# A change to a kernel

A Trainium2 kernel in raw Bass. Each change is traced through the code before it is run; then its result is given, and at the end why.

## The inputs

The reference program's inputs, by name, type and shape:

~~~text
x: float32 [8, 128, 512]
ctx_4096: float32 [8, 128, 512]
mask_BxSxS2_bk0: bool [8, 128, 128]
L0_attn_Wqkv: float32 [512, 384]
L0_attn_bqkv: float32 [384]
L0_attn_Wo: float32 [128, 512]
L0_attn_bo: float32 [512]
L0_xattn_position_bias: float32 [32, 128, 128]
L0_xattn_ln_weight: float32 [512]
L0_xattn_w_q: float32 [4096, 512]
L0_xattn_w_k: float32 [4096, 512]
L0_xattn_w_v: float32 [4096, 512]
L0_xattn_w_out: float32 [512, 4096]
L0_ffn_base_W: float32 [512, 512]
L0_ffn_router_W: float32 [8, 512]
L0_ffn_lora_A: float32 [8, 512, 16]
L0_ffn_lora_B: float32 [8, 16, 512]
~~~

## The kernel

This version passes the check below. Parts that the changes do not touch are left out, as marked.

~~~python
from contextlib import ExitStack
import concourse.bass as bass
from concourse import mybir
ALU = mybir.AluOpType
ACT = mybir.ActivationFunctionType
AX = mybir.AxisListType
F32 = mybir.dt.float32
F32R = mybir.dt.float32r
P = 128
B = 8
C = 512
KC = C // P
T = B * P
HEADS = 32
PAIR = 2
GROUPS = HEADS // PAIR
HALF = B // 2
BANK = 512
NE, NR = 8, 16
ROUTED = 256
QKV_COLS, OUT_COLS = slice(0, KC * 3 * P), slice(KC * 3 * P, KC * 3 * P + C)
PIECE = PAIR * C
QKA, WV, WO, QKB = range(4)
EPS = 1e-5
MASKED = -1e30
SCORE_SCALE = float(P) ** -0.5
LORA_SCALE = 32 / 16
def decoder_kernel(nc, x, ctx_t, mask, w_qkv, b_qkv, w_o, b_o, ln_w, pos_bias, weights, w_base, w_routed, w_lora_b, out):
    with ExitStack() as ctx:
        def sb(name, shape, dt=F32):
            return ctx.enter_context(nc.sbuf_tensor(name, shape, dt))
        def sem(name):
            return ctx.enter_context(nc.semaphore(name))
        acc = sb("acc", [P, B, C])
        rows = sb("rows", [P, B, C])
        xt = [sb("xt_hi", [P, KC, T], F32R), sb("xt_lo", [P, KC, T], F32R)]
        ct = [sb("ct_hi", [P, KC, T], F32R), sb("ct_lo", [P, KC, T], F32R)]
# ... lines 38 to 42 left out
        kt = sb("kt", [P, T])
        v = sb("v", [P, B, PAIR * P])
        probs = sb("probs", [P, B, P])
        probs_t = sb("probs_t", [P, B, P])
        bias = sb("bias", [P, PAIR, P])
        bias_mask = sb("bias_mask", [P, B, P])
        mask_add = sb("mask_add", [P, B, P])
        mask_raw = sb("mask_raw", [P, B, P], mask.dtype)
        has_key = sb("has_key", [P, B])
        b_o_rows = probs_t[:, 0:C // P, :].rearrange("p b n -> p (b n)")
        b_qkv_cols = sb("b_qkv_cols", [P, 3])
        ln_w_cols = sb("ln_w_cols", [P, KC])
        ident = sb("ident", [P, P])
        earlier = sb("earlier", [P, NE, NE])
        minus_half = sb("minus_half", [P, 2, HALF])
        stats = sb("stats", [P, B, 6])
        mean_var = sb("mean_var", [P, B, 2])
        spread = sb("spread", [P, 2, B])
        rstd = sb("rstd", [P, 2, B])
        rstd_rms = sb("rstd_rms", [P, B])
# ... lines 63 to 65 left out
        shift = sb("shift", [P, B])
# ... lines 67 to 80 left out
        ffn_cols = KC * C + KC * ROUTED + C
        ffn_raw = rows[:, :, :].rearrange("p b n -> p (b n)")[:, 0:ffn_cols]
        ffn = [t[:, :, :].rearrange("p c n -> p (c n)") for t in ct]
        base_s = [t[:, 0:KC * C].rearrange("p (c n) -> p c n", c=KC) for t in ffn]
        routed_s = [t[:, KC * C:KC * (C + ROUTED)].rearrange("p (c n) -> p c n", c=KC) for t in ffn]
        lora_b_s = [t[:, KC * (C + ROUTED):ffn_cols] for t in ffn]
        bank = [ctx.enter_context(nc.psum_tensor(f"bank{i}", [P, BANK], F32)) for i in range(8)]
        QK, SC, TO, VO = bank[0:2], bank[2:4], bank[4:6], bank[6:8]
        ROWS_T = SC + TO
        OWN_OUT = VO + SC + QK + SC
        LAST_OUT = (SC + VO + QK) + SC
        x_loaded = [sem(f"x_loaded{b}") for b in range(B)]
        raw_loaded = [sem(f"raw_loaded{p}") for p in range(4)]
        raw_qkv_loaded = sem("raw_qkv_loaded")
        raw_o_loaded = sem("raw_o_loaded")
        small_loaded = sem("small_loaded")
        mask_loaded = sem("mask_loaded")
        bias_loaded = sem("bias_loaded")
        ffn_loaded = sem("ffn_loaded")
# ... lines 100 to 107 left out
        rstd_ready = sem("rstd_ready")
        norm_step = sem("norm_step")
        residual_added = sem("residual_added")
        rows_ready = sem("rows_ready")
# ... lines 112 to 127 left out
        values_copied = sem("values_copied")
        bo_added = sem("bo_added")
        mask_step = sem("mask_step")
        mask_ready = sem("mask_ready")
        bias_mask_ready = sem("bias_mask_ready")
        qk_done = sem("qk_done")
        qk_copied = sem("qk_copied")
        v_done = sem("v_done")
# ... lines 136 to 143 left out
        probs_turned = sem("probs_turned")
        probs_t0_copied = sem("probs_t0_copied")
# ... lines 146 to 149 left out
        out_done = sem("out_done")
        out_added = sem("out_added")
# ... lines 152 to 161 left out
        def half(i):
            return slice(HALF * i, HALF * (i + 1))
        def cols(i, n=P):
            return slice(n * i, n * (i + 1))
        def tiles(bank_ap):
            return bank_ap[:, :].rearrange("p (b n) -> p b n", b=HALF)
        block = ctx.enter_context(nc.Block())
        @block.sync
        def _(sp):
            for b in range(HALF):
                sp.dma_start(acc[:, b, :], x[:, b, :]).then_inc(x_loaded[b], 16)
            sp.dma_start(raw_a[:, QKV_COLS], w_qkv).then_inc(raw_qkv_loaded, 16)
            for b in range(HALF, B):
                sp.dma_start(acc[:, b, :], x[:, b, :]).then_inc(x_loaded[b], 16)
            sp.dma_start(raw_a[:, OUT_COLS], w_o).then_inc(raw_o_loaded, 16)
            sp.dma_start(b_qkv_cols[:, :], b_qkv).then_inc(small_loaded, 16)
            sp.dma_start(ln_w_cols[:, :], ln_w).then_inc(small_loaded, 16)
            sp.dma_start(b_o_rows, b_o.partition_broadcast(P)).then_inc(small_loaded, 16)
            for c in range(KC):
                sp.dma_start(raw[:, c, :], ctx_t[:, c, :]).then_inc(raw_loaded[c], 16)
            sp.dma_start(mask_raw[:, :, :], mask).then_inc(mask_loaded, 16)
            sp.dma_start(bias[:, :, :], pos_bias[0]).then_inc(bias_loaded, 16)
            def load(piece, g):
                sp.dma_start(raw[:, piece, :], weights[g, piece]).then_inc(raw_loaded[piece], 16)
            for piece in range(4):
                sp.wait_ge(ct_lo_ready, piece + 1)
                load(piece, 0)
            for piece in (QKA, WV):
                sp.wait_ge(w_lo_ready[piece], 1)
                load(piece, 1)
            def refill(g, last=False):
                sp.wait_ge(w_lo_ready[QKB], g + 1)
                load(QKB, g + 1)
                sp.wait_ge(bias_mask_ready, PAIR * g + PAIR)
                sp.dma_start(bias[:, :, :], pos_bias[g + 1]).then_inc(bias_loaded, 16)
                if not last:
                    for piece in (QKA, WV):
                        sp.wait_ge(w_lo_ready[piece], g + 2)
                        load(piece, g + 2)
                sp.wait_ge(w_lo_ready[WO], g + 1)
                load(WO, g + 1)
# ... lines 203 to 206 left out
            for src, width in ((w_base, KC * C), (w_routed, KC * ROUTED), (w_lora_b, C)):
                sp.dma_start(ffn_raw[:, n:n + width], src).then_inc(ffn_loaded, 16)
                n += width
            for b in range(B):
                sp.wait_ge(result_ready, b + 1)
                sp.dma_start(out[:, b, :], acc[:, b, :]).then_inc(stored, 16)
            sp.wait_ge(stored, 16 * B)
        @block.gpsimd
        def _(pool):
            step = [0]
            def chained(ins):
                step[0] += 1
                ins.then_inc(const_step, 1)
                pool.wait_ge(const_step, step[0])
# ... lines 221 to 228 left out
            def rstd_chained(ins):
                rstd_steps[0] += 1
                ins.then_inc(rstd_step, 1)
                pool.wait_ge(rstd_step, rstd_steps[0])
            def root(layer, i):
                h, n = half(i), 2 if layer == 1 else 1
                pool.wait_ge(spread_ready, 2 * layer + i + 1)
                ins = pool.tensor_tensor(rstd[:, 0:n, h], spread[:, 0:n, h], minus_half[:, 0:n, :], ALU.pow)
                if layer == 1:
                    rstd_chained(ins)
                    ins = pool.tensor_tensor(rstd_rms[:, h], rstd[:, 0, h], rstd[:, 1, h], ALU.mult)
                if layer:
                    scale = rstd_rms if layer == 1 else rstd[:, 0, :]
                    rstd_chained(ins)
                    ins = pool.tensor_tensor(shift[:, h], neg_mean[:, h], scale[:, h], ALU.mult)
                ins.then_inc(rstd_ready, 1)
            root(0, 0)
            root(0, 1)
# ... lines 247 to 249 left out
            for c in range(KC):
                pool.wait_ge(ct_hi_ready, c + 1)
                pool.tensor_tensor(ct[1][:, c, :], raw[:, c, :], ct[0][:, c, :].bitcast(F32),
                                   ALU.subtract).then_inc(ct_lo_ready, 1)
            pool.wait_ge(mask_ready, 1)
            root(1, 0)
            root(1, 1)
            def add_mask(g):
                pool.wait_ge(bias_loaded, 16 * (g + 1))
                for j in range(PAIR):
                    pool.wait_ge(scores_biased, 2 * (PAIR * g + j + 1))
                    pool.tensor_tensor(bias_mask[:, :, :], mask_add[:, :, :],
                                       bias[:, j, :].unsqueeze(1).to_broadcast([P, B, P]),
                                       ALU.add).then_inc(bias_mask_ready, 1)
            with pool.Fori(0, GROUPS) as g:
                add_mask(g)
# ... lines 266 to 271 left out
        def _(pe):
            def three_pass(out_ap, pairs, start=True, stop=True):
                n = len(pairs) * 3
                k = 0
                for lhs, rhs in pairs:
                    for a, b in ((0, 0), (0, 1), (1, 0)):
                        ins = pe.matmul(out_ap, lhs[a], rhs[b], start=start and k == 0, stop=stop and k == n - 1)
                        k += 1
                return ins
            def turn_rows(layer, i):
                if i == 0 and layer:
                    pe.wait_ge(out_added, (0, B, B * (GROUPS + 1))[layer])
                pe.wait_ge(rows_ready, 2 * layer + i + 1)
                for c in range(KC):
                    n = KC * i + c
                    if n >= len(ROWS_T):
                        pe.wait_ge(xt_lo_ready, 2 * KC * layer + n - len(ROWS_T) + 1)
                    for t in range(HALF):
                        ins = pe.transpose(ROWS_T[n % len(ROWS_T)][:, cols(t)],
                                           rows[:, HALF * i + t, cols(c)], ident[:, :])
                    ins.then_inc(rows_t_done, 1)
            def scores(s, i):
                for t in range(HALF):
                    b = HALF * i + t
                    ins = pe.matmul(SC[i][:, cols(t)], qt[:, cols(b)], kt[:, cols(b)], start=True, stop=True)
                ins.then_inc(scores_done, 1)
            def turn_probs(s, halves=(0, 1), banks=TO):
                for i in halves:
                    pe.wait_ge(probs_ready, 2 * s + i + 1)
                    for t in range(HALF):
                        ins = pe.transpose(banks[i][:, cols(t)], probs[:, HALF * i + t, :], ident[:, :])
                    ins.then_inc(probs_turned, 1)
            def weigh_values(s, values, halves=(0, 1)):
                for i in halves:
                    pe.wait_ge((probs_t0_copied, probs_t1_copied)[i], s + 1)
                    for t in range(HALF):
                        b = HALF * i + t
                        ins = pe.matmul(TO[i][:, cols(t)], values(b), probs_t[:, b, :], start=True, stop=True)
                    ins.then_inc(pv_done, 1)
            def project_qk(g, j, parts=(0, 1), done=0):
                piece = (QKA, QKB)[j]
                pe.wait_ge(w_lo_ready[piece], g + 1)
                for part in parts:
                    src = (xt, ct)[part]
                    for i in range(2):
                        if done + i >= 2 or j or not isinstance(g, int) or g:
                            pe.wait_ge(qk_copied, 4 * (PAIR * g + j) + done + i - 1)
                        three_pass(QK[i][:, :],
                                   [([s[:, piece, cols(KC * part + c)] for s in w],
                                     [s[:, c, cols(i, BANK)] for s in src])
                                    for c in range(KC)]).then_inc(qk_done, 1)
                    done += 2
            def project_v(g, first):
                pe.wait_ge(w_lo_ready[WV], g + 1)
                for b in range(B):
                    if b >= 2:
                        pe.wait_ge(v_copied, B * g + b - 1)
                    else:
                        pe.wait_ge(out_added, b + 1 if first else B * g)
                    three_pass(VO[b % 2][:, 0:PAIR * P],
                               [([s[:, c, cols(b)] for s in ct], [s[:, WV, cols(c, PAIR * P)] for s in w])
                                for c in range(KC)]).then_inc(v_done, 1)
            def project_out(g, v_before):
                pe.wait_ge(w_lo_ready[WO], g + 1)
                pe.wait_ge(ot_lo_ready, 2 + 2 * PAIR * (g + 1))
                for b in range(B):
                    if b >= 2:
                        pe.wait_ge(out_added, B * (g + 1) + b - 1)
                    else:
                        pe.wait_ge(v_copied, v_before)
                    three_pass(VO[b % 2][:, :],
                               [([s[:, cols(j * B + b)] for s in ot], [s[:, WO, cols(j, C)] for s in w])
                                for j in range(PAIR)]).then_inc(out_done, 1)
            def head_scores(h):
                pe.wait_ge(qk_copied, 4 * h + 4)
                for i in range(2):
                    pe.wait_ge(scores_biased, 2 * h + i + 1)
                    scores(h + 1, i)
            def turn_head_probs(h):
                pe.wait_ge(ot_lo_ready, 2 * (h + 1))
                turn_probs(h + 1)
            def weigh_head_values(g, j):
                pe.wait_ge(v_copied, B * (g + 1))
                weigh_values(PAIR * g + j + 1, lambda b: v[:, b, cols(j)])
            def group(g, last=False):
                project_qk(g, 0)
                turn_head_probs(PAIR * g - 1)
                head_scores(PAIR * g)
                weigh_head_values(g - 1, 1)
                project_v(g, False)
                turn_head_probs(PAIR * g)
                if last:
                    project_qk(g, 1)
                    head_scores(PAIR * g + 1)
                    weigh_head_values(g, 0)
                    project_out(g - 1, B * (g + 1))
                else:
                    project_out(g - 1, B * (g + 1))
                    project_qk(g, 1)
                    weigh_head_values(g, 0)
                    head_scores(PAIR * g + 1)
            def last_out():
                g = GROUPS - 1
                def part(b, j):
                    return three_pass(LAST_OUT[b][:, :],
                                      [([s[:, cols(j * B + b)] for s in ot], [s[:, WO, cols(j, C)] for s in w])],
                                      start=(j == 0), stop=(j == 1))
                pe.wait_ge(qk_copied, 4 * HEADS)
                turn_probs(HEADS, banks=QK)
                pe.wait_ge(w_lo_ready[WO], GROUPS)
                pe.wait_ge(ot_lo_ready, 2 * HEADS)
                pe.wait_ge(scores_biased, 2 * HEADS + 2)
                part(0, 0)
                part(1, 0)
                pe.wait_ge(out_added, B * GROUPS)
                part(2, 0)
                part(3, 0)
# ... lines 389 to 392 left out
                for b in range(B):
                    if b >= 6:
                        pe.wait_ge(out_added, B * GROUPS + b - 6 + 1)
                        part(b, 0)
                    part(b, 1).then_inc(out_done, 1)
            def follow_rows(out_ap, lhs, layer, i):
                for c in range(KC):
                    pe.wait_ge(xt_lo_ready, 2 * KC * layer + KC * i + c + 1)
                    ins = three_pass(out_ap, [(lhs(c), [s[:, c, cols(i, BANK)] for s in xt])],
                                     start=(c == 0), stop=(c == KC - 1))
                return ins
            def project_qkv(i, parts=(0, 1, 2)):
                for part in parts:
                    n = 3 * i + part
                    if n >= 2:
                        pe.wait_ge(qkv_copied, n - 1)
                    follow_rows(QK[n % 2][:, :], lambda c: [s[:, c, cols(part)] for s in w_qkv_s],
                                0, i).then_inc(qkv_done, 1)
            def turn_values(i):
                pe.wait_ge(qkv_copied, 3 * (i + 1))
                for t in range(HALF):
                    ins = pe.transpose(VO[i][:, cols(t)], vt_a[:, cols(HALF * i + t)], ident[:, :])
                ins.then_inc(values_turned, 1)
            def own_values(i):
                pe.wait_ge(values_copied, i + 1)
                weigh_values(0, lambda b: vt_tiles[:, cols(b)], (i,))
            def own_out(i):
                pe.wait_ge(ot_lo_ready, i + 1)
                pe.wait_ge(w_o_lo_ready, 1)
                for b in range(HALF * i, HALF * (i + 1)):
                    if 4 <= b < 6:
                        pe.wait_ge(qk_copied, b - 4 + 1)
                    elif b >= 6:
                        pe.wait_ge(out_added, b - HALF + 1)
                    three_pass(OWN_OUT[b][:, :], [([s[:, cols(b)] for s in ot], w_o_s)]).then_inc(out_done, 1)
            pe.wait_ge(ident_ready, 1)
            turn_rows(0, 0)
            pe.wait_ge(w_qkv_lo_ready, 1)
            project_qkv(0)
            turn_rows(0, 1)
            turn_values(0)
            project_qkv(1, (0,))
            pe.wait_ge(xt_lo_ready, 2 * KC)
            scores(0, 0)
            project_qkv(1, (1, 2))
            pe.wait_ge(qkv_copied, 5)
            scores(0, 1)
            turn_values(1)
            turn_probs(0, (0,))
            pe.wait_ge(ct_lo_ready, KC)
            pe.wait_ge(qkv_copied, 6)
            project_qk(0, 0, (1,))
            own_values(0)
            turn_probs(0, (1,))
            own_out(0)
            own_values(1)
            own_out(1)
            project_v(0, True)
            turn_rows(1, 0)
            turn_rows(1, 1)
            for i in range(2):
                pe.wait_ge(qk_copied, i + 1)
                follow_rows(QK[i][:, :], lambda c: [s[:, QKA, cols(c)] for s in w], 1, i).then_inc(qk_done, 1)
            head_scores(0)
            project_qk(0, 1)
            turn_head_probs(0)
            weigh_head_values(0, 0)
            head_scores(1)
            with pe.Fori(1, GROUPS - 1) as g:
                group(g)
            group(GROUPS - 1, last=True)
            last_out()
            base_banks = QK + SC
            def routed(i):
                pe.wait_ge(xt_lo_ready, 2 * KC * 2 + KC * (i + 1))
                for t in range(HALF):
                    b = HALF * i + t
                    three_pass(VO[t // 2][:, cols(t % 2, ROUTED)],
                               [([s[:, c, cols(b)] for s in xt], [s[:, c, :] for s in routed_s])
                                for c in range(KC)]).then_inc(routed_done, 1)
            def base(i, some):
                for t in some:
                    b = HALF * i + t
                    if i:
                        pe.wait_ge(result_ready, t + 1)
                    elif t >= len(QK):
                        pe.wait_ge(xt_lo_ready, 2 * KC * 3)
                    three_pass(base_banks[t][:, :],
                               [([s[:, c, cols(b)] for s in xt], [s[:, c, :] for s in base_s])
                                for c in range(KC)], stop=False)
            def turn_mids(i):
                pe.wait_ge(mid_ready, i + 1)
                for t in range(HALF):
                    ins = pe.transpose(TO[i][:, cols(t)], probs[:, HALF * i + t, :], ident[:, :])
                ins.then_inc(mid_turned, 1)
            def lora(i):
                pe.wait_ge(mid_lo_ready, i + 1)
                for t in range(HALF):
                    b = HALF * i + t
                    three_pass(base_banks[t][:, :], [([s[:, cols(b)] for s in ot], lora_b_s)],
                               start=False).then_inc(ffn_done, 1)
            turn_rows(2, 0)
            pe.wait_ge(ffn_lo_ready, 1)
# ... lines 496 to 506 left out
        @block.scalar
        def _(act):
            def split_rows(layer, i):
                for c in range(KC):
                    n = KC * i + c
                    act.wait_ge(rows_t_done, 2 * KC * layer + n + 1)
                    to, of = xt[0][:, c, cols(i, BANK)], ROWS_T[n % len(ROWS_T)][:, :]
                    scale = ln_w_cols[:, c:c + 1] if layer == 1 else 1.0
                    act.activation(to, of, ACT.Copy, scale=scale).then_inc(xt_hi_ready, 1)
            def normalise(layer, i):
                act.wait_ge(rstd_ready, 2 * layer + i + 1)
                for b in range(HALF * i, HALF * (i + 1)):
                    scale = rstd_rms[:, b:b + 1] if layer == 1 else rstd[:, 0, b:b + 1]
                    ins = act.activation(rows[:, b, :], acc[:, b, :], ACT.Identity, scale=scale, bias=shift[:, b:b + 1])
                ins.then_inc(rows_ready, 1)
            def exponentials(s, i):
                act.wait_ge(max_ready, 2 * s + i + 1)
                for t in range(HALF):
                    b = HALF * i + t
                    ins = act.activation(probs[:, b, :], probs[:, b, :], ACT.Exp, bias=neg_max[:, b:b + 1],
                                         accum_out=sums[:, b:b + 1])
                ins.then_inc(exp_done, 1)
            def copy_probs_t(s, banks=TO):
                act.wait_ge(probs_turned, 2 * s + 1)
                act.copy(probs_t[:, half(0), :], tiles(banks[0])).then_inc(probs_t0_copied, 1)
            def split_out(s, j, halves=(0, 1)):
                for i in halves:
                    act.wait_ge(pv_done, 2 * s + i + 1)
                    act.copy(ot[0][:, cols(2 * j + i, BANK)], TO[i][:, :]).then_inc(ot_hi_ready, 1)
            def split_weights(piece, g):
                act.wait_ge(raw_loaded[piece], 16 * (g + 2))
                act.copy(w[0][:, piece, :], raw[:, piece, :]).then_inc(w_hi_ready[piece], 1)
            def copy_qk(g, j, k, done=None):
                n = 4 * (PAIR * g + j) + (k if done is None else done)
                act.wait_ge(qk_done, n + 1)
                act.copy((qt, kt)[k // 2][:, cols(k % 2, BANK)], QK[k % 2][:, :]).then_inc(qk_copied, 1)
            def copy_v(g, b):
                act.wait_ge(v_done, B * g + b + 1)
                act.copy(v[:, b, :], VO[b % 2][:, 0:PAIR * P]).then_inc(v_copied, 1)
            def group(g, last=False):
                exponentials(PAIR * g, 0)
                copy_qk(g, 0, 0)
                exponentials(PAIR * g, 1)
                copy_qk(g, 0, 1)
                act.wait_ge(qk_done, 8 * g)
                split_weights(QKB, g)
                copy_qk(g, 0, 2)
                copy_qk(g, 0, 3)
                copy_probs_t(PAIR * g)
                split_out(PAIR * g, 1)
                copy_v(g, 0)
                exponentials(PAIR * g + 1, 0)
                copy_v(g, 1)
                copy_v(g, 2)
                exponentials(PAIR * g + 1, 1)
                for b in range(3, B):
                    copy_v(g, b)
                copy_probs_t(PAIR * g + 1)
                if not last:
                    act.wait_ge(qk_done, 8 * g + 4)
                    split_weights(QKA, g + 1)
                    act.wait_ge(v_done, B * (g + 1))
                    split_weights(WV, g + 1)
                if last:
                    for k in range(4):
                        copy_qk(g, 1, k)
                    exponentials(HEADS, 0)
                    exponentials(HEADS, 1)
                    act.wait_ge(ffn_loaded, 48)
                    act.copy(ffn[0][:, 0:ffn_cols], ffn_raw[:, :]).then_inc(ffn_hi_ready, 1)
                act.wait_ge(out_done, B * (g + 1))
                split_weights(WO, g)
                if not last:
                    for k in range(4):
                        copy_qk(g, 1, k)
                split_out(PAIR * g + 1, 0)
            def copy_qkv(i, part):
                act.wait_ge(qkv_done, 3 * i + part + 1)
                act.activation((qt, kt, vt_a)[part][:, cols(i, BANK)], QK[(3 * i + part) % 2][:, :], ACT.Identity,
                               bias=b_qkv_cols[:, part:part + 1]).then_inc(qkv_copied, 1)
            def split_context(c):
                act.wait_ge(raw_loaded[c], 16)
                act.copy(ct[0][:, c, :], raw[:, c, :]).then_inc(ct_hi_ready, 1)
            act.wait_ge(raw_qkv_loaded, 16)
            act.copy(ot[0][:, QKV_COLS], raw_a[:, QKV_COLS]).then_inc(w_qkv_hi_ready, 1)
            split_rows(0, 0)
            act.wait_ge(raw_o_loaded, 16)
            act.copy(ot[0][:, OUT_COLS], raw_a[:, OUT_COLS]).then_inc(w_o_hi_ready, 1)
            act.wait_ge(small_loaded, 48)
            copy_qkv(0, 0)
            split_context(0)
            copy_qkv(0, 1)
            split_context(1)
            copy_qkv(0, 2)
            split_rows(0, 1)
            split_context(2)
            exponentials(0, 0)
            copy_qkv(1, 0)
            split_context(3)
            copy_qkv(1, 1)
            split_weights(QKA, 0)
            copy_qkv(1, 2)
            copy_probs_t(0)
            exponentials(0, 1)
            copy_qk(0, 0, 2, 0)
            split_weights(WV, 0)
            copy_qk(0, 0, 3, 1)
            split_out(0, 0)
            copy_v(0, 0)
            copy_v(0, 1)
            normalise(1, 0)
            for b in range(2, B):
                copy_v(0, b)
            split_rows(1, 0)
            normalise(1, 1)
            split_rows(1, 1)
            split_weights(QKB, 0)
            copy_qk(0, 0, 0, 2)
            copy_qk(0, 0, 1, 3)
            exponentials(1, 0)
            exponentials(1, 1)
            for k in range(4):
                copy_qk(0, 1, k)
            copy_probs_t(1)
            split_out(1, 0)
            act.wait_ge(qk_done, 4)
            split_weights(QKA, 1)
            act.wait_ge(v_done, B)
            split_weights(WV, 1)
            act.wait_ge(out_done, B)
            split_weights(WO, 0)
            with act.Fori(1, GROUPS - 1) as g:
                group(g)
            group(GROUPS - 1, last=True)
            copy_probs_t(HEADS, QK)
            split_out(HEADS, 1)
            act.wait_ge(ffn_lo_ready, 1)
            normalise(2, 0)
            split_rows(2, 0)
            normalise(2, 1)
            split_rows(2, 1)
            for i in range(2):
                act.wait_ge(logits_ready, i + 1)
                act.activation(gates[:, half(i), :], logits[:, half(i), :], ACT.Exp).then_inc(gates_exp, 1)
                act.wait_ge(mid_turned, i + 1)
                act.copy(ot[0][:, cols(i, BANK)], TO[i][:, :]).then_inc(mid_hi_ready, 1)
        @block.vector
        def _(dve):
            def add_out(n, b, banks=None):
                dve.wait_ge(out_done, B * n + b + 1)
                dve.tensor_tensor(acc[:, b, :], (banks or VO * HALF)[b][:, :], acc[:, b, :], ALU.add).then_inc(out_added, 1)
            def row_stats(layer, b):
                if layer == 0:
                    dve.wait_ge(x_loaded[b], 16)
                else:
                    dve.wait_ge(out_added, (0, 0, B * GROUPS)[layer] + b + 1)
                dve.bn_stats(stats[:, b, :], acc[:, b, :]).then_inc(stats_step, 1)
            spread_steps = [0]
            def spread_chained(ins):
                spread_steps[0] += 1
                ins.then_inc(spread_step, 1)
                dve.wait_ge(spread_step, spread_steps[0])
            def spreads(layer, i):
                h = half(i)
                var = mean_var[:, h, 1]
                dve.wait_ge(stats_step, B * layer + HALF * (i + 1))
                for b in range(HALF * i, HALF * (i + 1)):
                    ins = dve.bn_aggr(mean_var[:, b, :], stats[:, b, :])
                spread_chained(ins)
                dve.tensor_scalar(neg_mean[:, h], mean_var[:, h, 0], -1.0, None, ALU.mult)
                ins = dve.tensor_scalar(spread[:, 0, h], var, EPS, None, ALU.add)
                if layer == 1:
                    spread_chained(ins)
                    spread_chained(dve.reciprocal(spread[:, 1, h], spread[:, 0, h]))
                    spread_chained(dve.tensor_tensor(spread[:, 1, h], spread[:, 1, h], var, ALU.mult))
                    ins = dve.tensor_scalar(spread[:, 1, h], spread[:, 1, h], EPS, None, ALU.add)
                ins.then_inc(spread_ready, 1)
            def normalise(i):
                dve.wait_ge(rstd_ready, i + 1)
                for b in range(HALF * i, HALF * (i + 1)):
                    ins = dve.tensor_scalar(rows[:, b, :], acc[:, b, :], mean_var[:, b, 0:1], rstd[:, 0, b:b + 1],
                                            ALU.subtract, ALU.mult)
                ins.then_inc(rows_ready, 1)
            def add_normalised(i):
                h = half(i)
                dve.wait_ge(rstd_ready, 2 + i + 1)
                dve.tensor_scalar(gain[:, h], rstd[:, 0, h], 1.0, None, ALU.add)
                dve.tensor_tensor(offset[:, h], neg_mean[:, h], rstd[:, 0, h], ALU.mult).then_inc(norm_step, 1)
                dve.wait_ge(norm_step, i + 1)
                dve.wait_ge(rows_ready, 2 + i + 1)
                for b in range(HALF * i, HALF * (i + 1)):
                    ins = dve.tensor_scalar(acc[:, b, :], acc[:, b, :], gain[:, b:b + 1], offset[:, b:b + 1],
                                            ALU.mult, ALU.add)
                ins.then_inc(residual_added, 1)
            def split_rows(layer, i):
                for c in range(KC):
                    n = KC * i + c
                    dve.wait_ge(xt_hi_ready, 2 * KC * layer + n + 1)
                    of, hi = ROWS_T[n % len(ROWS_T)][:, :], xt[0][:, c, cols(i, BANK)].bitcast(F32)
                    to = xt[1][:, c, cols(i, BANK)]
                    if layer == 1:
                        ins = dve.scalar_tensor_tensor(out=to, in0=of, scalar=ln_w_cols[:, c:c + 1], in1=hi,
                                                       op0=ALU.mult, op1=ALU.subtract)
                    else:
                        ins = dve.tensor_tensor(to, of, hi, ALU.subtract)
                    ins.then_inc(xt_lo_ready, 1)
            def take_scores(s, i, add=True):
                dve.wait_ge(scores_done, 2 * s + i + 1)
                if add:
                    if i == 0:
                        dve.wait_ge(bias_mask_ready, s)
                    ins = dve.tensor_tensor(probs[:, half(i), :], tiles(SC[i]), bias_mask[:, half(i), :], ALU.add)
                else:
                    ins = dve.tensor_scalar(probs[:, half(i), :], tiles(SC[i]), SCORE_SCALE, None, ALU.mult)
                ins.then_inc(scores_biased, 1)
            def maxima(s, i):
                dve.wait_ge(scores_biased, 2 * s + i + 1)
                dve.tensor_reduce(neg_max[:, half(i)], probs[:, half(i), :], AX.X, ALU.max,
                                  negate=True).then_inc(max_ready, 1)
            def normalise_probs(s, i, masked=True):
                dve.wait_ge(exp_done, 2 * s + i + 1)
                dve.reciprocal(inv[:, half(i)], sums[:, half(i)]).then_inc(inv_ready, 1)
                dve.wait_ge(inv_ready, 2 * s + i + 1)
                scale = inv
                if masked:
                    dve.tensor_tensor(row_scale[:, half(i)], inv[:, half(i)], has_key[:, half(i)],
                                      ALU.mult).then_inc(scale_ready, 1)
                    dve.wait_ge(scale_ready, 2 * s - 2 + i + 1)
                    scale = row_scale
                dve.tensor_tensor(probs[:, half(i), :], probs[:, half(i), :],
                                  scale[:, half(i)].unsqueeze(2).to_broadcast([P, HALF, P]),
                                  ALU.mult).then_inc(probs_ready, 1)
            def copy_probs_t(s, banks=TO):
                dve.wait_ge(probs_turned, 2 * s + 2)
                dve.tensor_copy(probs_t[:, half(1), :], tiles(banks[1])).then_inc(probs_t1_copied, 1)
            def split_out(s, j, halves=(0, 1)):
                for i in halves:
                    dve.wait_ge(ot_hi_ready, 2 * s + i + 1)
                    c = cols(2 * j + i, BANK)
                    dve.tensor_tensor(ot[1][:, c], TO[i][:, :], ot[0][:, c].bitcast(F32),
                                      ALU.subtract).then_inc(ot_lo_ready, 1)
            def split_weights(piece, g):
                dve.wait_ge(w_hi_ready[piece], g + 1)
                dve.tensor_tensor(w[1][:, piece, :], raw[:, piece, :], w[0][:, piece, :].bitcast(F32),
                                  ALU.subtract).then_inc(w_lo_ready[piece], 1)
            def group(g, last=False):
                normalise_probs(PAIR * g, 0)
                normalise_probs(PAIR * g, 1)
                split_weights(QKB, g)
                copy_probs_t(PAIR * g)
                for i in range(2):
                    take_scores(PAIR * g + 1, i)
                for i in range(2):
                    maxima(PAIR * g + 1, i)
                split_out(PAIR * g, 1)
                for i in range(2):
                    normalise_probs(PAIR * g + 1, i)
                copy_probs_t(PAIR * g + 1)
                if last:
                    for i in range(2):
                        take_scores(HEADS, i)
                    for i in range(2):
                        maxima(HEADS, i)
                for b in range(B):
                    if b in (2, 5):
                        if last:
                            normalise_probs(HEADS, b // 4)
                        else:
                            split_weights((QKA, WV)[b // 4], g + 1)
                    add_out(g, b)
                split_weights(WO, g)
                split_out(PAIR * g + 1, 0)
                if not last:
                    for i in range(2):
                        take_scores(PAIR * g + 2, i)
                    for i in range(2):
                        maxima(PAIR * g + 2, i)
# ... lines 784 to 790 left out
            split_rows(0, 0)
            for b in range(HALF, B):
                row_stats(0, b)
            spreads(0, 1)
            normalise(1)
            split_rows(0, 1)
            def copy_values(i):
                dve.wait_ge(values_turned, i + 1)
                dve.tensor_copy(vt_tiles[:, cols(i, BANK)], VO[i][:, :]).then_inc(values_copied, 1)
            take_scores(0, 0, add=False)
            maxima(0, 0)
            copy_values(0)
            dve.wait_ge(small_loaded, 48)
            for b in range(B):
                dve.tensor_tensor(acc[:, b, :], acc[:, b, :], b_o_rows, ALU.add).then_inc(bo_added, 1)
            normalise_probs(0, 0, masked=False)
            dve.wait_ge(mask_loaded, 16)
            dve.tensor_scalar(mask_add[:, :, :], mask_raw[:, :, :], -1.0, -MASKED, ALU.add,
                              ALU.mult).then_inc(mask_ready, 1)
            dve.tensor_reduce(has_key[:, :], mask_raw[:, :, :], AX.X, ALU.max).then_inc(mask_step, 1)
            split_weights(QKA, 0)
            take_scores(0, 1, add=False)
            maxima(0, 1)
            copy_values(1)
            normalise_probs(0, 1, masked=False)
            split_weights(WV, 0)
            split_out(0, 0, (0,))
            copy_probs_t(0)
            dve.wait_ge(bo_added, B)
            for b in range(HALF):
                add_out(0, b, OWN_OUT)
            split_out(0, 0, (1,))
            for b in range(HALF):
                row_stats(1, b)
            spreads(1, 0)
            for b in range(HALF, B):
                add_out(0, b, OWN_OUT)
            for b in range(HALF, B):
                row_stats(1, b)
            spreads(1, 1)
            add_normalised(0)
            split_rows(1, 0)
            split_rows(1, 1)
            add_normalised(1)
            split_weights(QKB, 0)
            dve.wait_ge(mask_step, 1)
            for i in range(2):
                take_scores(1, i)
            for i in range(2):
                maxima(1, i)
            for i in range(2):
                normalise_probs(1, i)
            copy_probs_t(1)
            split_out(1, 0)
            for i in range(2):
                take_scores(2, i)
            for i in range(2):
                maxima(2, i)
            split_weights(QKA, 1)
            split_weights(WV, 1)
            split_weights(WO, 0)
            dve.wait_ge(residual_added, 2)
            with dve.Fori(1, GROUPS - 1) as g:
                group(g)
            group(GROUPS - 1, last=True)
            copy_probs_t(HEADS, QK)
            split_out(HEADS, 1)
            for b in range(HALF):
                add_out(GROUPS, b, LAST_OUT)
# ... lines 860 to 870 left out
            def chained(ins):
                steps[0] += 1
                ins.then_inc(route_step, 1)
                dve.wait_ge(route_step, steps[0])
            def route(i):
                h = half(i)
# ... lines 877 to 909 left out
            def split_mid(i):
                dve.wait_ge(mid_hi_ready, i + 1)
                dve.tensor_tensor(ot[1][:, cols(i, BANK)], TO[i][:, :], ot[0][:, cols(i, BANK)].bitcast(F32),
                                  ALU.subtract).then_inc(mid_lo_ready, 1)
            def results(i):
                for t in range(HALF):
                    b = HALF * i + t
                    dve.wait_ge(ffn_done, b + 1)
                    dve.tensor_tensor(acc[:, b, :], (QK + SC)[t][:, :], acc[:, b, :], ALU.add).then_inc(result_ready, 1)
            dve.wait_ge(consts_ready, 1)
            route(0)
# ... lines 921 to 925 left out
def kernel(x, ctx_4096, mask_BxSxS2_bk0, L0_attn_Wqkv, L0_attn_bqkv, L0_attn_Wo, L0_attn_bo,
# ... lines 927 to 931 left out
    def chunked(a):
        a = np.asarray(a)
        return a.reshape(KC, P, a.shape[1]).transpose(1, 0, 2).reshape(P, KC * a.shape[1])
# ... lines 935 to 937 left out
    for j, piece in ((0, QKA), (1, QKB)):
# ... lines 939 to 962 left out
    for name, a in arrays.items():
        a = np.ascontiguousarray(a)
        sent[f"in_{name}"] = a
        args.append(nc.dram_tensor(f"in_{name}", a.shape, mybir.dt.from_np(a.dtype), kind="ExternalInput").ap())
    args.append(nc.dram_tensor("out_rows", (P, B, C), F32, kind="ExternalOutput").ap())
# ... lines 968 to 971 left out
~~~

## The check

Each version is built for the chip and then run in the instruction-level simulator with its race detector on. The run must end, and the outputs must be finite and agree with the reference within bounds. A version can fail by a data race, a semaphore race, a deadlock, NaN or inf, wrong values, a read of memory that it has not written, or a refusal by the build. The simulator fills memory that was never written with NaN and refuses most reads of bytes that still belong to an earlier tile.

## Change 1, to the kernel above

~~~diff
--- before.py
+++ after.py
@@ -49,7 +49,7 @@
         mask_add = sb("mask_add", [P, B, P])
         mask_raw = sb("mask_raw", [P, B, P], mask.dtype)
         has_key = sb("has_key", [P, B])
-        b_o_rows = probs_t[:, 0:C // P, :].rearrange("p b n -> p (b n)")
+        b_o_rows = bias_mask[:, 0:C // P, :].rearrange("p b n -> p (b n)")
         b_qkv_cols = sb("b_qkv_cols", [P, 3])
         ln_w_cols = sb("ln_w_cols", [P, KC])
         ident = sb("ident", [P, P])
@@ -87,7 +87,7 @@
         bank = [ctx.enter_context(nc.psum_tensor(f"bank{i}", [P, BANK], F32)) for i in range(8)]
         QK, SC, TO, VO = bank[0:2], bank[2:4], bank[4:6], bank[6:8]
         ROWS_T = SC + TO
-        OWN_OUT = VO + SC + QK + SC
+        OWN_OUT = (SC + QK) * 2
         LAST_OUT = (SC + VO + QK) + SC
         x_loaded = [sem(f"x_loaded{b}") for b in range(B)]
         raw_loaded = [sem(f"raw_loaded{p}") for p in range(4)]
@@ -308,26 +308,27 @@
                         b = HALF * i + t
                         ins = pe.matmul(TO[i][:, cols(t)], values(b), probs_t[:, b, :], start=True, stop=True)
                     ins.then_inc(pv_done, 1)
-            def project_qk(g, j, parts=(0, 1), done=0):
+            def project_qk(g, j, steps=range(4), done=0):
                 piece = (QKA, QKB)[j]
                 pe.wait_ge(w_lo_ready[piece], g + 1)
-                for part in parts:
-                    src = (xt, ct)[part]
-                    for i in range(2):
-                        if done + i >= 2 or j or not isinstance(g, int) or g:
-                            pe.wait_ge(qk_copied, 4 * (PAIR * g + j) + done + i - 1)
-                        three_pass(QK[i][:, :],
-                                   [([s[:, piece, cols(KC * part + c)] for s in w],
-                                     [s[:, c, cols(i, BANK)] for s in src])
-                                    for c in range(KC)]).then_inc(qk_done, 1)
-                    done += 2
-            def project_v(g, first):
+                for k in steps:
+                    part, i = k // 2, k % 2
+                    if done >= 2 or j or not isinstance(g, int) or g:
+                        pe.wait_ge(qk_copied, 4 * (PAIR * g + j) + done - 1)
+                    three_pass(QK[i][:, :],
+                               [([s[:, piece, cols(KC * part + c)] for s in w],
+                                 [s[:, c, cols(i, BANK)] for s in (xt, ct)[part]])
+                                for c in range(KC)]).then_inc(qk_done, 1)
+                    done += 1
+            def project_v(g, some=range(B), first=False):
                 pe.wait_ge(w_lo_ready[WV], g + 1)
-                for b in range(B):
+                for b in some:
                     if b >= 2:
                         pe.wait_ge(v_copied, B * g + b - 1)
+                    elif first:
+                        pe.wait_ge(values_copied, b + 1)
                     else:
-                        pe.wait_ge(out_added, b + 1 if first else B * g)
+                        pe.wait_ge(out_added, B * g)
                     three_pass(VO[b % 2][:, 0:PAIR * P],
                                [([s[:, c, cols(b)] for s in ct], [s[:, WV, cols(c, PAIR * P)] for s in w])
                                 for c in range(KC)]).then_inc(v_done, 1)
@@ -358,7 +359,7 @@
                 turn_head_probs(PAIR * g - 1)
                 head_scores(PAIR * g)
                 weigh_head_values(g - 1, 1)
-                project_v(g, False)
+                project_v(g)
                 turn_head_probs(PAIR * g)
                 if last:
                     project_qk(g, 1)
@@ -420,10 +421,10 @@
                 pe.wait_ge(ot_lo_ready, i + 1)
                 pe.wait_ge(w_o_lo_ready, 1)
                 for b in range(HALF * i, HALF * (i + 1)):
-                    if 4 <= b < 6:
-                        pe.wait_ge(qk_copied, b - 4 + 1)
-                    elif b >= 6:
+                    if i:
                         pe.wait_ge(out_added, b - HALF + 1)
+                    elif b >= len(SC):
+                        pe.wait_ge(qk_copied, b - len(SC) + 1)
                     three_pass(OWN_OUT[b][:, :], [([s[:, cols(b)] for s in ot], w_o_s)]).then_inc(out_done, 1)
             pe.wait_ge(ident_ready, 1)
             turn_rows(0, 0)
@@ -441,20 +442,24 @@
             turn_probs(0, (0,))
             pe.wait_ge(ct_lo_ready, KC)
             pe.wait_ge(qkv_copied, 6)
-            project_qk(0, 0, (1,))
+            project_qk(0, 0, (2,), 0)
             own_values(0)
+            project_qk(0, 0, (3,), 1)
             turn_probs(0, (1,))
             own_out(0)
+            project_v(0, (0,), first=True)
             own_values(1)
+            project_v(0, (1,), first=True)
             own_out(1)
-            project_v(0, True)
+            project_v(0, range(2, B))
             turn_rows(1, 0)
             turn_rows(1, 1)
             for i in range(2):
                 pe.wait_ge(qk_copied, i + 1)
                 follow_rows(QK[i][:, :], lambda c: [s[:, QKA, cols(c)] for s in w], 1, i).then_inc(qk_done, 1)
+            project_qk(0, 1, (0,), 0)
             head_scores(0)
-            project_qk(0, 1)
+            project_qk(0, 1, (1, 2, 3), 1)
             turn_head_probs(0)
             weigh_head_values(0, 0)
             head_scores(1)
@@ -513,11 +518,18 @@
                     to, of = xt[0][:, c, cols(i, BANK)], ROWS_T[n % len(ROWS_T)][:, :]
                     scale = ln_w_cols[:, c:c + 1] if layer == 1 else 1.0
                     act.activation(to, of, ACT.Copy, scale=scale).then_inc(xt_hi_ready, 1)
-            def normalise(layer, i):
-                act.wait_ge(rstd_ready, 2 * layer + i + 1)
+            def normalise(b):
+                if b == 0:
+                    act.wait_ge(rstd_ready, 3)
+                ins = act.activation(rows[:, b, :], acc[:, b, :], ACT.Identity, scale=rstd_rms[:, b:b + 1],
+                                     bias=shift[:, b:b + 1])
+                if b == HALF - 1:
+                    ins.then_inc(rows_ready, 1)
+            def normalise_last(i):
+                act.wait_ge(rstd_ready, 4 + i + 1)
                 for b in range(HALF * i, HALF * (i + 1)):
-                    scale = rstd_rms[:, b:b + 1] if layer == 1 else rstd[:, 0, b:b + 1]
-                    ins = act.activation(rows[:, b, :], acc[:, b, :], ACT.Identity, scale=scale, bias=shift[:, b:b + 1])
+                    ins = act.activation(rows[:, b, :], acc[:, b, :], ACT.Identity, scale=rstd[:, 0, b:b + 1],
+                                         bias=shift[:, b:b + 1])
                 ins.then_inc(rows_ready, 1)
             def exponentials(s, i):
                 act.wait_ge(max_ready, 2 * s + i + 1)
@@ -600,50 +612,55 @@
             copy_qkv(0, 2)
             split_rows(0, 1)
             split_context(2)
-            exponentials(0, 0)
             copy_qkv(1, 0)
             split_context(3)
+            exponentials(0, 0)
+            split_weights(QKA, 0)
             copy_qkv(1, 1)
-            split_weights(QKA, 0)
+            split_weights(WV, 0)
             copy_qkv(1, 2)
             copy_probs_t(0)
             exponentials(0, 1)
             copy_qk(0, 0, 2, 0)
-            split_weights(WV, 0)
+            split_out(0, 0, (0,))
             copy_qk(0, 0, 3, 1)
-            split_out(0, 0)
             copy_v(0, 0)
+            split_out(0, 0, (1,))
             copy_v(0, 1)
-            normalise(1, 0)
-            for b in range(2, B):
+            split_weights(WO, 0)
+            copy_v(0, 2)
+            normalise(0)
+            copy_v(0, 3)
+            normalise(1)
+            normalise(2)
+            copy_v(0, 4)
+            normalise(3)
+            for b in range(5, B):
                 copy_v(0, b)
             split_rows(1, 0)
-            normalise(1, 1)
             split_rows(1, 1)
             split_weights(QKB, 0)
+            act.wait_ge(v_done, B)
+            split_weights(WV, 1)
             copy_qk(0, 0, 0, 2)
             copy_qk(0, 0, 1, 3)
+            act.wait_ge(qk_done, 4)
+            split_weights(QKA, 1)
             exponentials(1, 0)
             exponentials(1, 1)
             for k in range(4):
                 copy_qk(0, 1, k)
             copy_probs_t(1)
             split_out(1, 0)
-            act.wait_ge(qk_done, 4)
-            split_weights(QKA, 1)
-            act.wait_ge(v_done, B)
-            split_weights(WV, 1)
-            act.wait_ge(out_done, B)
-            split_weights(WO, 0)
             with act.Fori(1, GROUPS - 1) as g:
                 group(g)
             group(GROUPS - 1, last=True)
             copy_probs_t(HEADS, QK)
             split_out(HEADS, 1)
             act.wait_ge(ffn_lo_ready, 1)
-            normalise(2, 0)
+            normalise_last(0)
             split_rows(2, 0)
-            normalise(2, 1)
+            normalise_last(1)
             split_rows(2, 1)
             for i in range(2):
                 act.wait_ge(logits_ready, i + 1)
@@ -686,6 +703,12 @@
                 for b in range(HALF * i, HALF * (i + 1)):
                     ins = dve.tensor_scalar(rows[:, b, :], acc[:, b, :], mean_var[:, b, 0:1], rstd[:, 0, b:b + 1],
                                             ALU.subtract, ALU.mult)
+                ins.then_inc(rows_ready, 1)
+            def normalise_both():
+                dve.wait_ge(rstd_ready, 4)
+                for b in range(HALF, B):
+                    ins = dve.tensor_scalar(rows[:, b, :], acc[:, b, :], rstd_rms[:, b:b + 1], shift[:, b:b + 1],
+                                            ALU.mult, ALU.add)
                 ins.then_inc(rows_ready, 1)
             def add_normalised(i):
                 h = half(i)
@@ -797,24 +820,27 @@
             def copy_values(i):
                 dve.wait_ge(values_turned, i + 1)
                 dve.tensor_copy(vt_tiles[:, cols(i, BANK)], VO[i][:, :]).then_inc(values_copied, 1)
+            def add_b_o(i):
+                if i == 0:
+                    dve.wait_ge(small_loaded, 48)
+                for b in range(HALF * i, HALF * (i + 1)):
+                    dve.tensor_tensor(acc[:, b, :], acc[:, b, :], b_o_rows, ALU.add).then_inc(bo_added, 1)
             take_scores(0, 0, add=False)
             maxima(0, 0)
             copy_values(0)
-            dve.wait_ge(small_loaded, 48)
-            for b in range(B):
-                dve.tensor_tensor(acc[:, b, :], acc[:, b, :], b_o_rows, ALU.add).then_inc(bo_added, 1)
+            add_b_o(0)
             normalise_probs(0, 0, masked=False)
-            dve.wait_ge(mask_loaded, 16)
-            dve.tensor_scalar(mask_add[:, :, :], mask_raw[:, :, :], -1.0, -MASKED, ALU.add,
-                              ALU.mult).then_inc(mask_ready, 1)
-            dve.tensor_reduce(has_key[:, :], mask_raw[:, :, :], AX.X, ALU.max).then_inc(mask_step, 1)
+            add_b_o(1)
             split_weights(QKA, 0)
             take_scores(0, 1, add=False)
             maxima(0, 1)
             copy_values(1)
+            split_weights(WV, 0)
             normalise_probs(0, 1, masked=False)
-            split_weights(WV, 0)
             split_out(0, 0, (0,))
+            dve.wait_ge(mask_loaded, 16)
+            dve.tensor_scalar(mask_add[:, :, :], mask_raw[:, :, :], -1.0, -MASKED, ALU.add,
+                              ALU.mult).then_inc(mask_ready, 1)
             copy_probs_t(0)
             dve.wait_ge(bo_added, B)
             for b in range(HALF):
@@ -829,25 +855,27 @@
                 row_stats(1, b)
             spreads(1, 1)
             add_normalised(0)
+            normalise_both()
+            add_normalised(1)
             split_rows(1, 0)
             split_rows(1, 1)
-            add_normalised(1)
             split_weights(QKB, 0)
-            dve.wait_ge(mask_step, 1)
+            dve.tensor_reduce(has_key[:, :], mask_raw[:, :, :], AX.X, ALU.max).then_inc(mask_step, 1)
             for i in range(2):
                 take_scores(1, i)
             for i in range(2):
                 maxima(1, i)
+            split_weights(WV, 1)
+            dve.wait_ge(mask_step, 1)
             for i in range(2):
                 normalise_probs(1, i)
+            split_weights(QKA, 1)
             copy_probs_t(1)
             split_out(1, 0)
             for i in range(2):
                 take_scores(2, i)
             for i in range(2):
                 maxima(2, i)
-            split_weights(QKA, 1)
-            split_weights(WV, 1)
             split_weights(WO, 0)
             dve.wait_ge(residual_added, 2)
             with dve.Fori(1, GROUPS - 1) as g:
~~~

### Trace

1. Hunks in order.
   - `b_o_rows` moves from `probs_t[:, 0:4, :]` to `bias_mask[:, 0:4, :]`.
   - `OWN_OUT` becomes SC0, SC1, QK0, QK1, twice.
   - `project_qk` takes `steps`; `project_v` takes `some` and waits on `values_copied` when `first`.
   - `own_out` gets new bank waits (`qk_copied`, `out_added`).
   - The PE prologue splits `project_qk(0, 0)`, `project_v(0)` and `project_qk(0, 1)` and interleaves them.
   - ACT `normalise` goes per tile for b 0..3; `normalise_last` serves layer 2. The ACT prologue is reordered, and `split_weights(WO, 0)` loses its `out_done` wait.
   - DVE gains `normalise_both` (rows 4..7) and `add_b_o`; `mask_add`, `has_key` and the weight splits move.

2. `bias_mask` as holder of b_o. It has 4·128 = 512 columns, equal to C. The DMA increments `small_loaded`, and `add_b_o(0)` waits 48 before the first read. Can Pool's `add_mask(0)` overwrite it before the last b_o read? Pool first passes `root(1, 0)`, which needs `spread_ready` 3. DVE raises that after `dve.wait_ge(bo_added, B)`, so all eight adds have completed. The first DVE read of real masks waits `bias_mask_ready` 1. `probs_t` now has no b_o reader, so `add_b_o(1)` after `normalise_probs(0, 0)` cannot meet ACT's `copy_probs_t(0)`. Closed for the printed names.

3. `OWN_OUT` banks.
   - b=0 and b=1 write SC0 and SC1 after `ot_lo_ready` 1. DVE waited `scores_biased` 2 in `maxima(0, 1)` before that increment, so both score reads are over.
   - b=2 waits `qk_copied` 1 (QK0 read by `copy_qk(0, 0, 2, 0)`); b=3 waits 2 (QK1).
   - b=4..7 reuse SC0, SC1, QK0, QK1 and wait `out_added` 1, 2, 3, 4, the matching adds.
   - `turn_rows(1, 0)` waits `out_added` 8 before touching SC, and QK is next written after that wait too. The PSUM page of the Trainium skill makes any two engines on one bank and quadrant a collision; these waits separate each pair.

4. VO banks. `project_v(0, (0,), first=True)` waits `values_copied` 1, the copy that reads VO0; b=1 waits 2 for VO1. From b=2, `v_copied` b−1 gives 1 for VO0 and up to 6 for b=7. Nothing in `OWN_OUT` uses VO now, so the dropped `out_added` wait has no reader left to guard.

5. `project_qk` counting. In the prologue, k=2 with done=0 and k=3 with done=1 write QK0 and QK1 without a wait; `pe.wait_ge(qkv_copied, 6)` precedes both. `follow_rows` makes `qk_done` 3 and 4. `project_qk(0, 1, (0,), 0)` waits `qk_copied` 4+0−1 = 3, the third copy, which frees QK0. Steps 1, 2, 3 with done 1, 2, 3 wait 4, 5, 6. In a middle group, done 0..3 gives 8g−1 to 8g+2, the old `done + i - 1` series. Banks are k%2 and parts k//2, as before.

6. `qk_done` 5 now precedes `head_scores(0)`. Could ACT's `copy_qk(0, 1, 0)` overwrite `qt` while `scores(1, ·)` reads it? ACT first runs `exponentials(1, 1)`, which waits `max_ready` 4, reached only after `scores_done` 4. So both score halves have read `qt` and `kt`. The early projection touches QK0 only, while the scores write SC.

7. Deadlock run, first part.
   - ACT reaches `exponentials(0, 0)` with `qkv_copied` 4. PE's `scores(0, 0)` needs `xt_lo_ready` 8 and `project_qkv(1, (0,))`, which waits `qkv_copied` 2: available.
   - ACT splits of QKA and WV wait only on loads released by `ct_lo_ready`, all four context splits being earlier on ACT.
   - `copy_probs_t(0)` needs `probs_turned` 1; PE needs `qkv_copied` 6, already given, and `probs_ready` 1, which DVE gives after `add_b_o(0)`.
   - DVE's `split_out(0, 0, (0,))` needs `ot_hi_ready` 1, which ACT gives after `copy_qk(0, 0, 2, 0)`; PE issues `own_values(0)` right after that projection.
   - DVE's `copy_probs_t(0)` needs `probs_turned` 2 from PE, whose `probs_ready` 2 is already out. Then `own_out(0)` runs, `project_v` b=0, `own_values(1)`, b=1, and ACT's `split_out(0, 0, (1,))` gets `pv_done` 2.

8. Second part. `normalise(0)` on ACT waits `rstd_ready` 3. Pool needs `mask_ready` 1, which DVE now raises before `copy_probs_t(0)`, then `spread_ready` 3 after `add_out` 0..3; `own_out(0)` needs no later ACT work. ACT's `copy_v(0, 2)` needs PE past `own_out(1)`, which asks for `ot_lo_ready` 2 and `out_added` 4, both DVE. No cycle appears.

9. `rows_ready`: two engines increment it. ACT's `normalise(3)` makes 3. DVE's `add_normalised(0)` waits `rows_ready` 3 before `normalise_both`, which makes 4, so the order is fixed. `add_normalised(1)` waits 4 before changing acc 4..7. `normalise_both` computes acc·`rstd_rms` + `shift`; its wait `rstd_ready` 4 follows Pool's `shift` write, and `rstd_rms` was chained before that. The two pointer scalars share F32, as the vector page on scalar operands requires. PE's `turn_rows(1, 1)` needs `rows_ready` 4 and then `xt_lo_ready` 9 onward; DVE reaches `split_rows(1, 0)` without needing it.

10. Weight splits. ACT's `split_weights(WV, 1)` follows `v_done` 8, so `project_v(0)` has read w[WV]; `raw_loaded` 48 follows `w_lo_ready` 1, so DVE's old reads are over. QKA 1 follows `qk_done` 4. DVE takes WV before QKA, and SP's `refill` waits QKA then WV, with nothing between that depends on SP: no cycle. WO 0 without `out_done`: its w piece has no earlier printed reader, and ACT has already passed `pv_done` 2 and `v_done` 2.

11. Tail. `has_key` moves later but `dve.wait_ge(mask_step, 1)` stands before `normalise_probs(1, 0)`. DVE's `copy_probs_t(1)` needs `turn_head_probs(0)`, behind `qk_copied` 5 and 6, which ACT gives after `exponentials(1, 1)`; those need only `max_ready` 4. `take_scores(2, 0)` needs `bias_mask_ready` 2, from `scores_biased` 4. The loops start with the same counts as before. `normalise_last(i)` waits 5 and 6, equal to the old layer-2 values.

12. The definitions of `vt_a`, `vt_tiles`, `raw_a` and `w` are left out. If the tiles of `vt_tiles` that `own_values(1)` reads shared bytes with `v[:, 0, :]`, `copy_v(0, 0)` before it would conflict; if `vt_a` shared `bias_mask`, so would the b_o load. Nothing printed shows either.

13. Weighing: no printed line yields a fault. The riskiest new access is the early `qk_done` 5 against `qt`, closed by `act.wait_ge(max_ready, 2 * s + i + 1)` in `exponentials(1, 1)`. The b_o alias is closed by the `bo_added` wait ahead of `spread_ready` 3. The forecast is a pass, with hidden aliasing as the residual risk.

Verdict before the run: it passes the check (chance of passing: 83 in 100).

### Result

The version passed the check.

## Why change 1 passed

A near version failed with a data race:

~~~text
RaceCondition: Single-core race (core 0)
WRITE(probs_t) without proper synchronization with prior op READ(probs_t) which is DVE instruction #50, but this WRITE is only synchronized with DVE instructions through #46.
Prior Instruction I-2345 : DVE TensorTensor out=[dt.float32@acc_set+3584:[[4096, 128], [1, 512]]] in=[dt.float32@acc_set+3584:[[4096, 128], [1, 512]], dt.float32@probs_t_set:[[1024, 128], [1, 512]]] op=AluOpType.add  update:S[bo_added]++1
Current Instruction I-1904 : ACT TensorCopy wait:S[probs_turned]>=1 out=[dt.float32@probs_t_set:[[1024, 128], [1, 512]]] in=[dt.float32@bank4_set:[[512, 128], [1, 512]]]  update:S[probs_t0_copied]++1
~~~

From that version to this one:

~~~diff
--- before.py
+++ after.py
@@ -50,5 +50,5 @@
         mask_raw = sb("mask_raw", [P, B, P], mask.dtype)
         has_key = sb("has_key", [P, B])
-        b_o_rows = probs_t[:, 0:C // P, :].rearrange("p b n -> p (b n)")
+        b_o_rows = bias_mask[:, 0:C // P, :].rearrange("p b n -> p (b n)")
         b_qkv_cols = sb("b_qkv_cols", [P, 3])
         ln_w_cols = sb("ln_w_cols", [P, KC])
~~~

The easiest place to break is the buffer that lends its bytes to `b_o_rows`. The change moves `add_b_o(1)` behind `normalise_probs(0, 0, masked=False)`, so the adds on tiles 4 to 7 follow the `probs_ready` increment that releases PE's transpose and then ACT's `copy_probs_t(0)`.

In the near version `b_o_rows` still lay in `probs_t`. The message names that pair: DVE #50, the add at `acc_set+3584` (3584/512 = tile 7), reads `probs_t`, while ACT's write behind `probs_turned`>=1 is ordered only through DVE #46. That is likely the multiply that raises `probs_ready`, with four adds following it. The opening kernel also kept b_o in `probs_t`, but there all eight adds stood before `normalise_probs(0, 0, masked=False)`.

Here `b_o_rows = bias_mask[:, 0:C // P, :]` takes the bytes away from ACT. Their next printed writer is Pool's `add_mask`, behind `root(1, 0)`, which waits `spread_ready` 3. DVE raises that only after `dve.wait_ge(bo_added, B)`, so all eight reads are over.

The rule is in the message: a write must be synchronized with prior reads of its bytes. The Trainium skill's architecture overview adds that engines synchronize only through semaphores.

The trace in hindsight. The forecast was right. Step 2 decided it: it asked whether `add_mask(0)` can overwrite b_o, closed it with `spread_ready` 3 behind `dve.wait_ge(bo_added, B)`, and noted that the late `add_b_o(1)` cannot meet ACT's `copy_probs_t(0)`, which is the pair of the near version's message. Steps 10 and 12 rested on left-out lines: where `vt_a`, `vt_tiles`, `raw_a` and `w` lie, and that the WO piece has "no earlier printed reader". The result settles those doubts for the simulator; a run on the chip is not run.

To carry over. When reads of a borrowed buffer are moved past the increment that lets another engine go on, find the next writer of those bytes and check that its chain of waits covers the last moved read.
